# A change to a kernel

A Trainium2 kernel in raw Bass. Each change is traced through the code before it is run; then its result is given, and at the end why.

## The inputs

From the reference program:

~~~python
kernel_name = 'mk_prb_d2_jaxref_r8_1374e3'
~~~

The reference program's inputs, by name, type and shape:

~~~text
L0_attn_x: float32 [32, 256, 128]
L0_attn_W_qkv: float32 [128, 384]
L0_attn_W_out: float32 [128, 128]
L0_ffn_router_w: float32 [64, 128]
L0_ffn_e_bias: float32 [64]
L0_ffn_Wg: float32 [64, 128, 64]
L0_ffn_Wu: float32 [64, 128, 64]
L0_ffn_Wd: float32 [64, 64, 128]
L0_ffn_SWg: float32 [128, 128]
L0_ffn_SWu: float32 [128, 128]
L0_ffn_SWd: float32 [128, 128]
L1_attn_Wq: float32 [128, 128]
L1_attn_bq: float32 [128]
L1_attn_Wk: float32 [128, 128]
L1_attn_bk: float32 [128]
L1_attn_Wv: float32 [128, 128]
L1_attn_bv: float32 [128]
L1_attn_Wm1: float32 [256, 128]
L1_attn_bm1: float32 [128]
L1_attn_Wm2: float32 [128, 128]
L1_attn_bm2: float32 [128]
L1_attn_Wo: float32 [256, 128]
L1_attn_bo: float32 [128]
L1_ffn_gate_w: float32 [8, 128]
L1_ffn_w1: float32 [8, 256, 128]
L1_ffn_w2: float32 [8, 128, 256]
L1_ffn_w3: float32 [8, 256, 128]
~~~

## The kernel

This version passes the check below. Parts that the changes do not touch are left out, as marked.

~~~python
from contextlib import ExitStack
import concourse.bass as bass
import numpy as np
from concourse import mybir
FP32 = mybir.dt.float32
FP32R = mybir.dt.float32r
INT32 = mybir.dt.int32
ALU = mybir.AluOpType
ACT = mybir.ActivationFunctionType
AX = mybir.AxisListType.X
P = 128
SEQ = 256
TOKENS = 32 * SEQ
CHUNK = 512
ROWS = CHUNK // P
SEQS = CHUNK // SEQ
CHUNKS = TOKENS // CHUNK
HEADS, HEAD = 16, 8
ROPE_BASE = 500000.0
EXPERTS0, FF0, GROUPS0, TOP_GROUPS0, TOP0, SCALE0 = 64, 64, 8, 4, 8, 2.5
EXPERTS1, FF1, TOP1 = 8, 256, 2
WINDOW, TOP_KEYS = 4, 8
PAIRS0 = EXPERTS0 * FF0 // P
TILES0 = PAIRS0 + 1
HALVES1 = FF1 // P
PARTS1 = EXPERTS1 * HALVES1
FAR = -1.0e30
CHOSEN = -5.0e29
EPS_LN, EPS_DEN, EPS_W = 1e-5, 1e-6, 1e-20
KEYS = [(0, P), (P, SEQ)]
KEYCOLS = P + SEQ
STAGES_W = 4
RING = 4
LAG = 3
HBUFS = 4
TILES = CHUNKS * TILES0
BLOCKS1 = TOKENS * TOP1 // CHUNK + EXPERTS1 - 1
UNITS1 = BLOCKS1 * HALVES1
REGION = TOKENS
SPARE1 = EXPERTS1 - 1
SLOTS = EXPERTS1 * REGION + SPARE1 * CHUNK
KEY0 = 1 << 17
BUFS1 = 5
PROLOGUE_SPLITS = 22
SPLITS = TILES0 + PARTS1
ZERO_ROWS = 4096
# ... lines 47 to 49 left out
FINISH0 = [(2, "yT"), (3, "y_add")]
ROUTE0 = [(0, "stats0"), (2, "norm0"), (4, "xT0"), (5, "x_lo0"), (8, "logit0"), (12, "score_exp"), (13, "sigmoid0"), (14, "sigmoid1"),
          (15, "choice"), (16, "pair4"), (17, "pair2"), (18, "pair1"), (19, "gtop"), (20, "gstrike"), (21, "groups"), (22, "top8"),
          (23, "strike"), (24, "weigh"), (26, "coefT"), (27, "coef_lo")]
ROUTE1 = [(4, "stats1"), (6, "norm1"), (7, "xT1"), (8, "x_lo1"), (9, "logit1"), (10, "top1"), (12, "gate_exp"), (13, "softmax"), (14, "select"),
          (15, "rank"), (16, "key"), (17, "first2"), (18, "slot"), (19, "send0"), (20, "send1"), (21, "send2"), (22, "send3")]
ATTENTION1 = [(10, "q1"), (11, "k1"), (12, "s0"), (13, "s0_mask"), (13, "s1"), (14, "s1_mask"), (18, "top"), (19, "strike0"), (20, "strike1"),
              (21, "attend_exp"), (21, "v1"), (22, "near"), (23, "self"), (24, "sum0"), (24, "add1"), (25, "sum1"), (25, "add2"), (26, "add3"),
              (27, "add4"), (27, "p0"), (28, "p1"), (29, "mixa"), (30, "mixa_add"), (30, "mixl"), (31, "mixl_add")]
PREP1 = [(28, "w1"), (29, "fold"), (30, "fold_lo"), (31, "zero")]
TAKES = {"xT0": "x_lo0", "logit0": "score_exp", "coefT": "coef_lo", "kv0": "kv0", "kv1": "kv1", "kv2": "kv2", "kv3": "kv3",
         "q": "q_cos", "q_swap": "q_sin", "kvsum": "kvmask", "den": "den_inv", "num": "mix", "mixT": "mixT", "yT": "y_add", "fold": "fold_lo",
         "xT1": "x_lo1", "logit1": "top1", "rank": "key", "q1": "q1", "k1": "k1", "s0": "s0_mask", "s1": "s1_mask", "v1": "v1", "p0": "p0",
         "p1": "p1", "near": "near", "self": "add4", "mixa": "mixa_add", "mixl": "mixl_add", "xsT": "xs_lo", "ysT": "ys"}
def make_plan():
    plan = [[] for _ in range(TILES)]
    prologue = []
    n = 0
    for _, what in ROUTE0:
        prologue.append((what, 0))
        if n < PROLOGUE_SPLITS:
            prologue.append(("split", n))
            n += 1
    for g in range(TILES):
        c, j = divmod(g, TILES0)
        if n < SPLITS:
            plan[g].append(("split", n))
            n += 1
        steps = [(FINISH0, c - 1)] if c > 0 else []
        steps += [(ATTENTION0, c)]
        steps += [(ROUTE0, c + 1)] if c + 1 < CHUNKS else []
        steps += [(ROUTE1, c - 1), (ATTENTION1, c - 1)] if c > 0 else [(PREP1, 0)]
        plan[g] += [(what, key) for table, key in steps for at, what in table if at == j]
    tail = [(what, CHUNKS - 1) for _, what in FINISH0 + ROUTE1] + [("table", 0), ("xsT", 0), ("xs_lo", 0)]
    units = [[] for _ in range(UNITS1 + LAG + 3)]
    for u, steps in enumerate(units):
        t, f = divmod(u, HALVES1)
        if f == 0 and t >= 3 and t - 3 < BLOCKS1:
            steps.append(("ys", t - 3))
        if t + 1 < BLOCKS1:
            steps.append(("xs_lo" if f else "xsT", t + 1))
        if f == 1 and t >= 2 and t - 2 < BLOCKS1:
            steps.append(("ysT", t - 2))
        steps += [(what, CHUNKS - 1) for at, what in ATTENTION1 if at - 10 == u]
        if u == 30:
            steps.append(("rows", 0))
    used, count, held, free = {}, [0, 0], {}, [0, 1]
    for what, key in prologue + [s for steps in plan for s in steps] + tail + [s for steps in units for s in steps]:
        if what in TAKES:
            assert free, (what, key, held)
            b = free.pop(0)
            used[what, key] = (b, count[b])
            count[b] += 1
            held.setdefault((TAKES[what], key), []).append(b)
        free += held.pop((what, key), [])
    return prologue, plan, tail, units, used
def build_program(nc, x, ffn_w, att0_w, att0_f, att0_c, e_bias, att1_w, att1_f, att1_b, att1_c, common_c, out):
    ctx = ExitStack()
    with ctx:
        def sb(name, shape, dtype=FP32, within=ctx):
            return within.enter_context(nc.sbuf_tensor(name, [P] + list(shape), dtype))
        def sem(name):
            return ctx.enter_context(nc.semaphore(name))
        def dram(name, shape, dtype=FP32):
            return nc.dram_tensor(name, tuple(shape), dtype, kind="Internal").ap()
        slots_x, slots_y = dram("slots_x", [SLOTS, P]), dram("slots_y", [BLOCKS1 * CHUNK, P])
        x1_kept = dram("x1_kept", [CHUNKS, P, CHUNK])
        w_kept = dram("w_kept", [PARTS1, P, 2 * 2 * P])
        xres = sb("xres", [RING, ROWS, P])
        xnT = sb("xnT", [2, 2, CHUNK], FP32R)
        xnT1 = sb("xnT1", [2, CHUNK], FP32R)
        coefT = sb("coefT", [2, CHUNK], FP32R)
        coef = sb("coef", [ROWS, 2, EXPERTS0])
        silu_h = sb("silu_h", [HBUFS, CHUNK])
        yT = sb("yT", [CHUNK])
        rows0 = sb("rows0", [CHUNK])
        rows1 = sb("rows1", [CHUNK])
        mix_a = sb("mix_a", [CHUNK])
        k_low = mix_a
        common = sb("common", [3 * P + 64 + 8 + 16 + 64 + BLOCKS1])
        ident, neg_before, neg_ones, pick = common[:, 0:P], common[:, P:2 * P], common[:, 2 * P:3 * P], common[:, 3 * P:3 * P + 64]
        region0, steps16, upto8, numbers = (common[:, 3 * P + a:3 * P + b] for a, b in ((64, 72), (72, 88), (88, 152), (152, 152 + BLOCKS1)))
        w_out = sb("w_out", [P])
        pick_pair = sb("pick_pair", [2, 2, 64], FP32R)
        stats = sb("stats", [2, ROWS, 6])
        mean_var = sb("mean_var", [2, ROWS, 2])
        rstd = sb("rstd", [2, ROWS])
# ... lines 137 to 152 left out
        sfc = sb("sfc", [ROWS * EXPERTS0])
        struck = sb("struck", [ROWS * EXPERTS0])
        hi4, lo4 = (struck[:, n * P:(n + 1) * P].rearrange("p (g e) -> p g e", e=4) for n in range(2))
        hi2, mi2, lo2 = (coef[:, n].rearrange("p a b -> p (a b)").rearrange("p (g e) -> p g e", e=2)[:, 0:ROWS * GROUPS0] for n in range(3))
        g_a = sb("g_a", [ROWS, GROUPS0])
        g_top = sb("g_top", [ROWS, 8])
        g_four = sb("g_four", [ROWS, 8])
        g_m = sb("g_m", [ROWS, GROUPS0])
        best0 = sb("best0", [ROWS, 8])
        wsum0 = sb("wsum0", [ROWS])
# ... lines 163 to 166 left out
        b_q, b_k, b_v, b_m1, b_m2, b_o = (b1[:, n:n + 1] for n in range(6))
# ... lines 168 to 207 left out
        w_down = sb("w_down", [BUFS1, HALVES1, P])
# ... lines 209 to 220 left out
        PICKS = CHUNKS * ROWS * TOP1
        starts = sb("starts", [EXPERTS1])
        jump = sb("jump", [EXPERTS1])
        beyond = sb("beyond", [PICKS, EXPERTS1])
        moved = sb("moved", [PICKS])
        y_of = sb("y_of", [CHUNKS, ROWS, TOP1], INT32)
        raw0 = silu_h[:, :, :].rearrange("p a b -> p (a b)")[:, 0:4 * P + EXPERTS0]
        def bank(name):
            return ctx.enter_context(nc.psum_tensor(name, [P, CHUNK], FP32))
        ps_gate = [bank("ps_gate0"), bank("ps_gate1")]
        ps_up = [bank("ps_up0"), bank("ps_up1")]
        ps_coef = bank("ps_coef")
        ps_y = bank("ps_y")
        ps_side = [bank("ps_side0"), bank("ps_side1")]
        x_in = [sem(f"x_in{n}") for n in range(RING)]
        w_in = [sem(f"w_in{n}") for n in range(STAGES_W)]
        common_in, raw0_in, c0_in, w_out_in, bias0_in, w_dn_in = (sem(n) for n in ("common_in", "raw0_in", "c0_in", "w_out_in", "bias0_in", "w_dn_in"))
        raw1_in, causal_in, f1_in, b1_in = (sem(n) for n in ("raw1_in", "causal_in", "f1_in", "b1_in"))
        w_kept_out = [sem("w_kept_out0"), sem("w_kept_out1")]
        zero_out, x1_out, x1_in, sent, stored = (sem(n) for n in ("zero_out", "x1_out", "x1_in", "sent", "stored"))
        xs_in, wb_in, wd_in, ys_out = ([sem(f"{n}{b}") for b in range(BUFS1)] for n in ("xs_in", "wb_in", "wd_in", "ys_out"))
        yg_in = [sem(f"yg_in{n}") for n in range(RING)]
        pe_gate, pe_up, pe_coef, pe_down, pe_mix = (sem(n) for n in ("pe_gate", "pe_up", "pe_coef", "pe_down", "pe_mix"))
        act_silu, act_y = (sem(n) for n in ("act_silu", "act_y"))
        dve_h1, dve_h = (sem(n) for n in ("dve_h1", "dve_h"))
        pool_pick = sem("pool_pick")
        act_whi, dve_wlo = sem("act_whi"), sem("dve_wlo")
        side_done = [sem("side_done0"), sem("side_done1")]
        side_read = [sem("side_read0"), sem("side_read1")]
        dve_const, act_w0, dve_w0, pool_clear, pool_zero, act_w1, dve_w1, act_fold, dve_table = (
            sem(n) for n in ("dve_const", "act_w0", "dve_w0", "pool_clear", "pool_zero", "act_w1", "dve_w1", "act_fold", "dve_table"))
        dve_var, pool_rstd, act_norm, act_xhi = ([sem(f"{n}{layer}") for layer in range(2)] for n in ("dve_var", "pool_rstd", "act_norm", "act_xhi"))
        coef_rows, act_chi = sem("coef_rows"), sem("act_chi")
        dve_kparts, pool_krope, pool_kmin, pool_qrope, pool_qmin = (
            sem(n) for n in ("dve_kparts", "pool_krope", "pool_kmin", "pool_qrope", "pool_qmin"))
        act_kexp, act_qexp, act_qrelu, dve_kfeat, pool_qfeat, dve_mix = (
# ... lines 257 to 260 left out
        act_xshi, dve_out, dve_rows = sem("act_xshi"), sem("dve_out"), sem("dve_rows")
        dve_own = sem("dve_own")
        prologue, plan, tail, units, used = make_plan()
        def done(what, key):
            b, n = used[what, key]
            return side_done[b], n + 1
        def read(what, key):
            b, n = used[what, key]
            return side_read[b], n + 1
        def wait_bank(eng, what, key):
            b, n = used[what, key]
            if n > 0:
                eng.wait_ge(side_read[b], n)
            return ps_side[b]
        def side_bank(what, key):
            return ps_side[used[what, key][0]]
        def f32(ap):
            return ap.bitcast(FP32)
        def seqs(ap):
            return ap.rearrange("p (s t) -> p s t", s=SEQS)
        def by_row(ap):
            return ap.rearrange("p (r e) -> p r e", r=ROWS)
        def flat(ap):
            return ap.rearrange("p r d -> p (r d)")
        def tile_of(g):
            return divmod(g, TILES0)
        def scaled_before(g):
            c, j = tile_of(g)
            return c * PAIRS0 + j
        def scaled(g):
            return g < TILES and g % TILES0 < PAIRS0
# ... lines 292 to 296 left out
        ZEROS = EXPERTS1 * REGION // ZERO_ROWS
        def sync(eng):
            def load_weights(n):
                eng.dma_start(w_raw[:, n % STAGES_W], ffn_w[n, :, 0:2 * P].rearrange("p (k d) -> p k d", k=2)).then_inc(w_in[n % STAGES_W], 16)
            def load_x(c):
                eng.dma_start(xres[:, c % RING], x_rows[c]).then_inc(x_in[c % RING], 16)
            def clear(n):
                rows = slots_x[n * ZERO_ROWS:(n + 1) * ZERO_ROWS] if n < ZEROS else slots_x[EXPERTS1 * REGION:]
                m = ZERO_ROWS // CHUNK if n < ZEROS else SPARE1
                eng.dma_start(rows.rearrange("(p m r) d -> p m (r d)", p=P, m=m),
                              rows1[:, :].unsqueeze(1).to_broadcast([P, m, CHUNK])).then_inc(zero_out, 16)
# ... lines 308 to 313 left out
            for n in range(STAGES_W):
                load_weights(n)
            eng.dma_start(w_dn[:, :], ffn_w[0:TILES0, :, 2 * P:].rearrange("n p d -> p n d")).then_inc(w_dn_in, 16)
            for c in range(1, RING):
                load_x(c)
            eng.dma_start(raw1[:, :], att1_w).then_inc(raw1_in, 16)
            eng.dma_start(causal[:, :], att1_c).then_inc(causal_in, 16)
            eng.dma_start(f1[:, :], att1_f).then_inc(f1_in, 16)
            eng.dma_start(b1[:, :], att1_b).then_inc(b1_in, 16)
            eng.wait_ge(pool_clear, 1)
            cleared = 0
            for n in range(SPLITS):
                eng.wait_ge(dve_wlo, n + 1)
                if n + STAGES_W < SPLITS:
                    load_weights(n + STAGES_W)
                if n >= TILES0:
                    k = n - TILES0
                    eng.dma_start(w_kept[k].rearrange("p (a b d) -> p a b d", a=2, b=2), f32(w_split[:, k % 2])).then_inc(w_kept_out[k % 2], 16)
                if n >= 12 and n % 2 == 0 and cleared <= ZEROS:
                    clear(cleared)
                    cleared += 1
            while cleared <= ZEROS:
                clear(cleared)
                cleared += 1
            def keep_x1(c):
                eng.wait_ge(*read("mixl", c))
                eng.dma_start(x1_kept[c], flat(xres[:, c % RING])).then_inc(x1_out, 16)
            for c in range(CHUNKS - 1):
                keep_x1(c)
                if c + RING < CHUNKS:
                    eng.wait_ge(x1_out, 16 * (c + 1))
                    load_x(c + RING)
            first_blocks(eng)
            for t in range(BLOCKS1):
                if t + BUFS1 < BLOCKS1:
# ... lines 349 to 358 left out
        def load_block(eng, t):
            if t >= BUFS1:
                eng.wait_ge(pe_down, TILES + HALVES1 * (t - BUFS1 + 1))
                eng.wait_ge(*done("xsT", t - BUFS1))
            row = eng.value_load(block_row[0:1, t:t + 1], min_val=0, max_val=SLOTS - CHUNK)
            part = eng.value_load(block_w[0:1, t:t + 1], min_val=0, max_val=PARTS1 - HALVES1)
            eng.dma_start(xs[:, t % BUFS1], slots_x[bass.ds(row, CHUNK)].rearrange("(r p) d -> p r d", p=P)).then_inc(xs_in[t % BUFS1], 16)
            eng.dma_start(f32(w_block[:, t % BUFS1]).rearrange("p h a b d -> p h (a b d)"),
                          w_kept[bass.ds(part, HALVES1)].rearrange("h p d -> p h d")).then_inc(wb_in[t % BUFS1], 16)
            eng.dma_start(w_down[:, t % BUFS1], ffn1_w[bass.ds(part, HALVES1), :, 2 * P:].rearrange("h p d -> p h d")).then_inc(wd_in[t % BUFS1], 16)
        def first_blocks(eng):
            eng.wait_ge(dve_table, 1)
            eng.wait_ge(pe_down, TILES)
            eng.wait_ge(sent, 16 * TOP1 * ROWS * CHUNKS)
            for k in range(2):
                eng.wait_ge(w_kept_out[k], 16 * PARTS1 // 2)
            for t in range(BUFS1):
                load_block(eng, t)
        def store_block(eng, t):
            eng.wait_ge(*read("ysT", t))
            eng.dma_start(slots_y[t * CHUNK:(t + 1) * CHUNK].rearrange("(r p) d -> p r d", p=P), ys[:, t % BUFS1]).then_inc(ys_out[t % BUFS1], 16)
        def tensor(eng):
            def mm3(dst, w, m, start=True, stop=True):
                eng.matmul(dst, w[0], m[0], start=start, stop=False)
                eng.matmul(dst, w[1], m[0], start=False, stop=False)
                return eng.matmul(dst, w[0], m[1], start=False, stop=stop)
            def halves(key):
                return xnT[:, key % 2, 0], xnT[:, key % 2, 1]
            def halves1():
                return xnT1[:, 0], xnT1[:, 1]
            def row(both, r):
                return tuple(h[:, r * P:(r + 1) * P] for h in both)
            def w0_part(lo, hi):
                return w0[:, 0, lo:hi], w0[:, 1, lo:hi]
            def w1_part(n):
                return w1[:, 0, n * P:(n + 1) * P], w1[:, 1, n * P:(n + 1) * P]
            def transposes(ps, rows, n=ROWS):
                for r in range(n):
                    ins = eng.transpose(ps[:, r * P:(r + 1) * P], rows[:, r * P:(r + 1) * P], ident)
                return ins
            def first_products(g):
                c, j = tile_of(g)
                gu = w_gu[:, j]
                eng.wait_ge(*read("xT0", c))
                if c == 0:
                    eng.wait_ge(dve_wlo, j + 1)
                if g >= 2:
                    eng.wait_ge(act_silu, g - 1)
                mm3(ps_gate[g % 2][:, :], (gu[:, 0, 0], gu[:, 0, 1]), halves(c)).then_inc(pe_gate)
                if g >= 1:
                    broadcast_coef(g - 1)
                if g >= 2:
                    eng.wait_ge(dve_h1, g - 1)
                mm3(ps_up[g % 2][:, :], (gu[:, 1, 0], gu[:, 1, 1]), halves(c)).then_inc(pe_up)
            def broadcast_coef(g):
                c, j = tile_of(g)
                if not scaled(g):
                    return
                eng.wait_ge(*read("coefT", c))
                eng.wait_ge(pool_pick, scaled_before(g) + 1)
                if g > 0:
                    eng.wait_ge(dve_h, scaled_before(g))
                eng.matmul(ps_coef[:, :], pick_pair[:, j % 2].rearrange("p a b -> p (a b)"), coefT[:, c % 2], start=True, stop=True).then_inc(pe_coef)
            def h_ready(g):
                if scaled(g):
                    eng.wait_ge(dve_h, scaled_before(g) + 1)
                else:
                    eng.wait_ge(dve_h1, g + 1)
# ... lines 427 to 439 left out
            def first_of_unit(u):
                g = TILES + u
                t, f = divmod(u, HALVES1)
                w, xt = w_block[:, t % BUFS1, f], (xsT[:, t % 2, 0], xsT[:, t % 2, 1])
                eng.wait_ge(*read("xsT", t))
                eng.wait_ge(wb_in[t % BUFS1], 16 * (t // BUFS1 + 1))
                eng.wait_ge(act_silu, g - 1)
                mm3(ps_gate[g % 2][:, :], (w[:, 0, 0], w[:, 0, 1]), xt).then_inc(pe_gate)
                eng.wait_ge(dve_h1, g - 1)
                mm3(ps_up[g % 2][:, :], (w[:, 1, 0], w[:, 1, 1]), xt).then_inc(pe_up)
            def last_of_unit(u):
                g = TILES + u
                t, f = divmod(u, HALVES1)
                h_ready(g)
                eng.wait_ge(wd_in[t % BUFS1], 16 * (t // BUFS1 + 1))
                if f == 0:
                    if t == 1:
                        eng.wait_ge(dve_h, CHUNKS * PAIRS0)
                    eng.wait_ge(act_y, CHUNKS + max(t - 1, 0))
                eng.matmul((ps_y, ps_coef)[t % 2][:, :], w_down[:, t % BUFS1, f], silu_h[:, g % HBUFS],
                           start=f == 0, stop=f == HALVES1 - 1).then_inc(pe_down)
            def step(what, key):
                if what in TAKES:
# ... lines 463 to 477 left out
                elif what == "coefT":
                    eng.wait_ge(coef_rows, key + 1)
                    for r in range(ROWS):
                        ins = eng.transpose(ps[:, r * P:(r + 1) * P], coef[:, r].rearrange("p a b -> p (a b)"), ident)
                    ins.then_inc(signal)
                elif what == "yT":
                    eng.wait_ge(act_y, key + 1)
                    transposes(ps, yT).then_inc(signal)
                elif what in ("kv0", "kv1", "kv2", "kv3"):
                    eng.wait_ge(*read("xT0", key))
                    mm3(ps[:, 0:2 * P], row(halves(key), int(what[2])), w0_part(2 * P, 4 * P)).then_inc(signal)
                elif what == "q":
# ... lines 490 to 601 left out
        def vector(eng):
            own = [0]
            def keep(ins):
                own[0] += 1
                ins.then_inc(dve_own)
            def wait_own():
                eng.wait_ge(dve_own, own[0])
            def times_coef(g):
                if scaled(g):
                    s = g % HBUFS
                    eng.wait_ge(dve_h1, g + 1)
                    eng.wait_ge(pe_coef, scaled_before(g) + 1)
                    eng.tensor_tensor(silu_h[:, s], ps_coef[:, :], silu_h[:, s], ALU.mult).then_inc(dve_h)
            def times_up(g):
                s = g % HBUFS
                eng.wait_ge(act_silu, g + 1)
                eng.wait_ge(pe_up, g + 1)
                eng.tensor_tensor(silu_h[:, s], ps_up[g % 2][:, :], silu_h[:, s], ALU.mult).then_inc(dve_h1)
            def layer_stats(layer, c):
                for r in range(ROWS):
                    ins = eng.bn_stats(stats[:, layer, r], xres[:, c % RING, r])
                keep(ins)
                wait_own()
                for r in range(ROWS):
                    ins = eng.bn_aggr(mean_var[:, layer, r], stats[:, layer, r])
                keep(ins)
                wait_own()
                eng.tensor_scalar(rstd[:, layer], mean_var[:, layer, :, 1], EPS_LN, None, ALU.add)
                eng.tensor_scalar(shift[:, layer], mean_var[:, layer, :, 0], -1.0, None, ALU.mult).then_inc(dve_var[layer])
            def step(what, key):
# ... lines 632 to 650 left out
                    eng.tensor_tensor(xnT[:, c % 2, 1], side_bank("xT0", c)[:, :], f32(xnT[:, c % 2, 0]), ALU.subtract).then_inc(read("xT0", c)[0])
# ... lines 652 to 722 left out
                elif what == "weigh":
# ... lines 724 to 729 left out
                    wait_own()
                    keep(eng.reciprocal(wsum0[:, :], wsum0[:, :]))
                    wait_own()
                    for k in range(2):
                        ins = eng.scalar_tensor_tensor(coef[:, :, k], by_row(struck[:, :]), SCALE0,
                                                       wsum0[:, :].unsqueeze(2).to_broadcast([P, ROWS, EXPERTS0]), ALU.mult, ALU.mult)
                    ins.then_inc(coef_rows)
                elif what == "coef_lo":
                    eng.wait_ge(act_chi, c + 1)
                    eng.tensor_tensor(coefT[64:P, c % 2], side_bank("coefT", c)[64:P, :], f32(coefT[64:P, c % 2]), ALU.subtract).then_inc(
                        read("coefT", c)[0])
                elif what in ("kv0", "kv1", "kv2", "kv3"):
                    r = int(what[2])
                    half, ps = (r % 2) * P, side_bank(what, c)
# ... lines 744 to 789 left out
                    eng.tensor_tensor(flat(xres[:, c % RING]), side_bank("yT", c)[:, :], flat(xres[:, c % RING]), ALU.add).then_inc(read("yT", c)[0])
# ... lines 791 to 972 left out
            def combine(c):
                eng.wait_ge(yg_in[c % RING], 16 * TOP1 * ROWS * (c // RING + 1))
                for k in range(TOP1):
                    if k == 0:
                        wait_own()
                    for r in range(ROWS):
                        ins = eng.scalar_tensor_tensor(x1_back[:, c, r], yg[:, c % RING, r, k], gw[:, c, r, k:k + 1], x1_back[:, c, r],
                                                       ALU.mult, ALU.add)
                    if k == 0:
                        keep(ins)
                        wait_own()
                ins.then_inc(dve_out)
# ... lines 985 to 1012 left out
        def scalar(eng):
            def silu(g):
                s = g % HBUFS
                if g >= HBUFS:
                    eng.wait_ge(pe_down, g - HBUFS + 1)
                else:
                    eng.wait_ge(dve_w0, 1)
                eng.wait_ge(pe_gate, g + 1)
                eng.activation(silu_h[:, s], ps_gate[g % 2][:, :], ACT.Silu).then_inc(act_silu)
            def y_out(c):
                if c > 0:
                    eng.wait_ge(*done("yT", c - 1))
                eng.wait_ge(pe_down, (c + 1) * TILES0)
                eng.copy(yT[:, :], ps_y[:, :]).then_inc(act_y)
            def ys_out_of_bank(t):
                eng.wait_ge(*(done("ysT", t - 1) if t > 0 else done("yT", CHUNKS - 1)))
                eng.wait_ge(pe_down, TILES + HALVES1 * (t + 1))
                eng.activation(yT[:, :], (ps_y, ps_coef)[t % 2][:, :], ACT.Identity, bias=b_o).then_inc(act_y)
            def layer_norm(layer, c):
                rows = (rows0, rows1)[layer]
                eng.wait_ge(pool_rstd[layer], 2 * (c + 1))
                for r in range(ROWS):
                    ins = eng.activation(rows[:, r * P:(r + 1) * P], xres[:, c % RING, r], ACT.Identity, bias=shift[:, layer, r:r + 1],
                                         scale=rstd[:, layer, r:r + 1])
                ins.then_inc(act_norm[layer])
            def step(what, key):
# ... lines 1039 to 1072 left out
                elif what == "score_exp":
                    eng.wait_ge(*done("logit0", c))
                    if c > 0:
                        eng.wait_ge(coef_rows, c)
                    eng.activation(score0[:, :], side_bank("logit0", c)[:, 0:ROWS * EXPERTS0], ACT.Exp, scale=-1.0).then_inc(read("logit0", c)[0])
                elif what == "coefT":
                    eng.wait_ge(*done("coefT", c))
                    if c >= 2:
                        eng.wait_ge(pe_coef, (c - 1) * PAIRS0)
                    eng.copy(coefT[:, c % 2], side_bank("coefT", c)[:, :]).then_inc(act_chi)
                elif what in ("kv0", "kv1", "kv2", "kv3"):
                    r = int(what[2])
                    eng.wait_ge(dve_kparts, ROWS * c + r + 1)
                    eng.copy(v0[:, r, 0:P], side_bank(what, c)[:, P:2 * P]).then_inc(read(what, c)[0])
                elif what == "feat_exp":
                    eng.wait_ge(pool_kmin, c + 1)
# ... lines 1089 to 1168 left out
                for what, key in units[u]:
                    step(what, key)
        def gpsimd(eng):
            def pick_experts(g):
                j = g % TILES0
                if not scaled(g):
                    return
                n = scaled_before(g)
                eng.wait_ge(common_in, 16)
                if n >= 2:
                    eng.wait_ge(pe_coef, n - 1)
                eng.tensor_copy(pick_pair[:, j % 2], pick[:, 2 * j:2 * j + 2].unsqueeze(2).to_broadcast([P, 2, 64])).then_inc(pool_pick)
            def step(what, key):
                c = key
                if what in ("stats0", "stats1"):
                    layer = int(what[5])
                    if layer == 0 and c == 0:
                        eng.wait_ge(dve_const, 1)
                    eng.wait_ge(dve_var[layer], c + 1)
                    eng.tensor_tensor(rstd[:, layer], rstd[:, layer], minus_half[:, :], ALU.pow).then_inc(pool_rstd[layer])
                    eng.wait_ge(pool_rstd[layer], 2 * c + 1)
                    eng.tensor_tensor(shift[:, layer], shift[:, layer], rstd[:, layer], ALU.mult).then_inc(pool_rstd[layer])
                elif what == "k_rope":
                    eng.wait_ge(dve_kparts, ROWS * (c + 1))
                    eng.tensor_tensor(kf[:, :], kf[:, :], tmp0[:, :], ALU.add).then_inc(pool_krope)
                elif what == "q_swap":
                    eng.wait_ge(pool_krope, c + 1)
                    if c > 0:
                        eng.wait_ge(pe_mix, c)
                    eng.tensor_scalar(k_low[:, :], kf[:, :], 0.0, None, ALU.min).then_inc(pool_kmin)
                elif what == "q_sin":
                    eng.wait_ge(*read("q", c))
                    eng.wait_ge(*read("q_swap", c))
                    eng.tensor_tensor(qf[:, :], qf[:, :], tmp0[:, :], ALU.add).then_inc(pool_qrope)
                elif what == "q_min":
                    eng.wait_ge(pool_qrope, c + 1)
                    eng.tensor_scalar(tmp0[:, :], qf[:, :], 0.0, None, ALU.min).then_inc(pool_qmin)
                elif what == "q_feat":
                    eng.wait_ge(act_qrelu, c + 1)
                    eng.tensor_tensor(qf[:, :], qf[:, :], tmp0[:, :], ALU.add).then_inc(pool_qfeat)
                elif what == "zero":
                    eng.wait_ge(*done("fold", 0))
                    for k in range(2):
                        eng.wait_ge(w_kept_out[k], 16 * PARTS1 // 2)
                    eng.memset(near[:, :, 0:WINDOW], 0.0).then_inc(pool_zero)
                elif what in ("send0", "send1", "send2", "send3"):
                    r = int(what[4])
                    eng.wait_ge(dve_slot, c + 1)
                    eng.wait_ge(act_norm[1], c + 1)
                    eng.wait_ge(zero_out, 16 * (ZEROS + 1))
                    for k in range(TOP1):
                        eng.indirect_dma_start(slots_x, bass.IndirectOffsetOnAxis(slot_of[:, c, r, k:k + 1], 0), rows1[:, r * P:(r + 1) * P],
                                               None).then_inc(sent, 16)
                elif what in ("add2", "add3", "add4"):
                    k = int(what[3])
                    eng.wait_ge(act_msg, WINDOW * c + k)
                    if k > 2:
                        eng.wait_ge(pool_heard, 3 * c + k - 2)
                    eng.tensor_tensor(msg[:, 0], msg[:, 0], msg[:, 1 + k % 2], ALU.add).then_inc(pool_heard)
            def fetch(c):
                if c >= RING:
                    eng.wait_ge(dve_out, c - RING + 1)
                for r in range(ROWS):
                    for k in range(TOP1):
                        eng.indirect_dma_start(yg[:, c % RING, r, k], None, slots_y, bass.IndirectOffsetOnAxis(y_of[:, c, r, k:k + 1], 0)).then_inc(
                            yg_in[c % RING], 16)
            eng.memset(rows1[:, :], 0.0).then_inc(pool_clear)
            for what, key in prologue:
                step(what, key)
            pick_experts(0)
            for g in range(TILES):
                if g + 1 < TILES:
                    pick_experts(g + 1)
                for what, key in plan[g]:
                    step(what, key)
            for what, key in tail:
# ... lines 1245 to 1255 left out
        def _(eng):
            sync(eng)
        @block.tensor
        def _(eng):
            tensor(eng)
        @block.vector
        def _(eng):
            vector(eng)
        @block.scalar
        def _(eng):
            scalar(eng)
        @block.gpsimd
        def _(eng):
            gpsimd(eng)
def shape_constants():
    ident = np.eye(P, dtype=np.float32)
    pick = (np.arange(P)[:, None] % 64 == np.arange(64)[None, :]).astype(np.float32)
    neg_before = -(np.arange(P)[:, None] < np.arange(P)[None, :]).astype(np.float32)
    neg_ones = -np.ones((P, P), np.float32)
    region0 = KEY0 - REGION * np.arange(EXPERTS1)
    steps16 = CHUNK * np.arange(16)
    upto8 = (np.arange(EXPERTS1)[None, :] <= np.arange(EXPERTS1)[:, None]).reshape(-1)
    small = np.concatenate([region0, steps16, upto8, np.arange(BLOCKS1)]).astype(np.float32)
    common = np.concatenate([ident, neg_before, neg_ones, pick, np.broadcast_to(small, (P, small.size))], 1)
    head = np.arange(P) // HEAD
    same_head = (head[:, None] == head[None, :]).astype(np.float32)
    inv_freq = (np.float32(1.0) / np.float32(ROPE_BASE) ** (np.arange(0, HEAD, 2, dtype=np.float32) / np.float32(HEAD))).astype(np.float32)
    freqs = np.arange(SEQ, dtype=np.float32)[:, None] * inv_freq[None, :]
    angle = np.tile(np.concatenate([freqs, freqs], 1), (1, HEADS))
    cos, sin = np.cos(angle), np.sin(angle)
    sign = np.where(np.arange(P) % HEAD < HEAD // 2, -1.0, 1.0).astype(np.float32)
    sin = sin * sign[None, :]
    scale = np.float32(HEAD ** -0.5)
    by_row = lambda t: t.reshape(2, P, P).transpose(1, 0, 2).reshape(P, SEQ)
    att0 = np.concatenate([same_head, cos.T * scale, sin.T * scale, by_row(cos), by_row(sin),
                           (head[:, None] == np.arange(HEADS)[None, :]).astype(np.float32)], 1)
    tri = np.where(np.arange(P)[None, :] > np.arange(P)[:, None], FAR, 0.0)
    att1 = np.concatenate([tri, np.zeros((P, P)), tri], 1)
    return tuple(np.ascontiguousarray(t.astype(np.float32)) for t in (common, att0, att1))
def kernel(**inputs):
# ... lines 1296 to 1301 left out
    def paired(w):
        return w.reshape(pairs, 2, P, FF0).transpose(0, 2, 1, 3).reshape(pairs, P, P)
    tiles0 = cat([paired(a["L0_ffn_Wg"]), paired(a["L0_ffn_Wu"]), a["L0_ffn_Wd"].reshape(pairs, P, P)], 2)
    shared = cat([a["L0_ffn_SWg"], a["L0_ffn_SWu"], a["L0_ffn_SWd"]], 1)[None]
    def halves(w):
        return w.reshape(PARTS1, P, P).transpose(0, 2, 1)
# ... lines 1308 to 1324 left out
    args = [nc.dram_tensor(f"in_{k}", v.shape, mybir.dt.from_np(v.dtype), kind="ExternalInput").ap() for k, v in arrays.items()]
    out = nc.dram_tensor("out", (TOKENS, P), FP32, kind="ExternalOutput").ap()
# ... lines 1327 to 1330 left out
~~~

## The check

Each version is built for the chip and then run in the instruction-level simulator with its race detector on. The run must end, and the outputs must be finite and agree with the reference within bounds. A version can fail by a data race, a semaphore race, a deadlock, NaN or inf, wrong values, a read of memory that it has not written, or a refusal by the build. The simulator fills memory that was never written with NaN and refuses most reads of bytes that still belong to an earlier tile.

## Change 1, to the kernel above

~~~diff
--- before.py
+++ after.py
@@ -33,6 +33,9 @@
 RING = 4
 LAG = 3
 HBUFS = 4
+COEF_TILES = 4
+COEF_RING = 3
+COEF_LOADS = PAIRS0 // COEF_TILES
 TILES = CHUNKS * TILES0
 BLOCKS1 = TOKENS * TOP1 // CHUNK + EXPERTS1 - 1
 UNITS1 = BLOCKS1 * HALVES1
@@ -50,14 +53,14 @@
 FINISH0 = [(2, "yT"), (3, "y_add")]
 ROUTE0 = [(0, "stats0"), (2, "norm0"), (4, "xT0"), (5, "x_lo0"), (8, "logit0"), (12, "score_exp"), (13, "sigmoid0"), (14, "sigmoid1"),
           (15, "choice"), (16, "pair4"), (17, "pair2"), (18, "pair1"), (19, "gtop"), (20, "gstrike"), (21, "groups"), (22, "top8"),
-          (23, "strike"), (24, "weigh"), (26, "coefT"), (27, "coef_lo")]
+          (23, "strike"), (24, "weigh"), (26, "coefT")]
 ROUTE1 = [(4, "stats1"), (6, "norm1"), (7, "xT1"), (8, "x_lo1"), (9, "logit1"), (10, "top1"), (12, "gate_exp"), (13, "softmax"), (14, "select"),
           (15, "rank"), (16, "key"), (17, "first2"), (18, "slot"), (19, "send0"), (20, "send1"), (21, "send2"), (22, "send3")]
 ATTENTION1 = [(10, "q1"), (11, "k1"), (12, "s0"), (13, "s0_mask"), (13, "s1"), (14, "s1_mask"), (18, "top"), (19, "strike0"), (20, "strike1"),
               (21, "attend_exp"), (21, "v1"), (22, "near"), (23, "self"), (24, "sum0"), (24, "add1"), (25, "sum1"), (25, "add2"), (26, "add3"),
               (27, "add4"), (27, "p0"), (28, "p1"), (29, "mixa"), (30, "mixa_add"), (30, "mixl"), (31, "mixl_add")]
 PREP1 = [(28, "w1"), (29, "fold"), (30, "fold_lo"), (31, "zero")]
-TAKES = {"xT0": "x_lo0", "logit0": "score_exp", "coefT": "coef_lo", "kv0": "kv0", "kv1": "kv1", "kv2": "kv2", "kv3": "kv3",
+TAKES = {"xT0": "x_lo0", "logit0": "score_exp", "coefT": "coefT", "kv0": "kv0", "kv1": "kv1", "kv2": "kv2", "kv3": "kv3",
          "q": "q_cos", "q_swap": "q_sin", "kvsum": "kvmask", "den": "den_inv", "num": "mix", "mixT": "mixT", "yT": "y_add", "fold": "fold_lo",
          "xT1": "x_lo1", "logit1": "top1", "rank": "key", "q1": "q1", "k1": "k1", "s0": "s0_mask", "s1": "s1_mask", "v1": "v1", "p0": "p0",
          "p1": "p1", "near": "near", "self": "add4", "mixa": "mixa_add", "mixl": "mixl_add", "xsT": "xs_lo", "ysT": "ys"}
@@ -93,8 +96,10 @@
         steps += [(what, CHUNKS - 1) for at, what in ATTENTION1 if at - 10 == u]
         if u == 30:
             steps.append(("rows", 0))
-    used, count, held, free = {}, [0, 0], {}, [0, 1]
+    used, count, held, free = {}, [0, 0, 0], {}, [0, 1, 2]
     for what, key in prologue + [s for steps in plan for s in steps] + tail + [s for steps in units for s in steps]:
+        if (what, key) == tail[0]:
+            free.remove(2)
         if what in TAKES:
             assert free, (what, key, held)
             b = free.pop(0)
@@ -114,23 +119,24 @@
             return nc.dram_tensor(name, tuple(shape), dtype, kind="Internal").ap()
         slots_x, slots_y = dram("slots_x", [SLOTS, P]), dram("slots_y", [BLOCKS1 * CHUNK, P])
         x1_kept = dram("x1_kept", [CHUNKS, P, CHUNK])
+        coef_kept = dram("coef_kept", [CHUNKS, EXPERTS0, CHUNK])
         w_kept = dram("w_kept", [PARTS1, P, 2 * 2 * P])
         xres = sb("xres", [RING, ROWS, P])
         xnT = sb("xnT", [2, 2, CHUNK], FP32R)
         xnT1 = sb("xnT1", [2, CHUNK], FP32R)
-        coefT = sb("coefT", [2, CHUNK], FP32R)
-        coef = sb("coef", [ROWS, 2, EXPERTS0])
+        coef = sb("coef", [ROWS, EXPERTS0])
+        coefT = sb("coefT", [CHUNK])
+        coef_b = sb("coef_b", [COEF_RING, COEF_TILES, CHUNK])
         silu_h = sb("silu_h", [HBUFS, CHUNK])
         yT = sb("yT", [CHUNK])
         rows0 = sb("rows0", [CHUNK])
         rows1 = sb("rows1", [CHUNK])
         mix_a = sb("mix_a", [CHUNK])
         k_low = mix_a
-        common = sb("common", [3 * P + 64 + 8 + 16 + 64 + BLOCKS1])
-        ident, neg_before, neg_ones, pick = common[:, 0:P], common[:, P:2 * P], common[:, 2 * P:3 * P], common[:, 3 * P:3 * P + 64]
-        region0, steps16, upto8, numbers = (common[:, 3 * P + a:3 * P + b] for a, b in ((64, 72), (72, 88), (88, 152), (152, 152 + BLOCKS1)))
+        common = sb("common", [3 * P + 8 + 16 + 64 + BLOCKS1])
+        ident, neg_before, neg_ones = common[:, 0:P], common[:, P:2 * P], common[:, 2 * P:3 * P]
+        region0, steps16, upto8, numbers = (common[:, 3 * P + a:3 * P + b] for a, b in ((0, 8), (8, 24), (24, 88), (88, 88 + BLOCKS1)))
         w_out = sb("w_out", [P])
-        pick_pair = sb("pick_pair", [2, 2, 64], FP32R)
         stats = sb("stats", [2, ROWS, 6])
         mean_var = sb("mean_var", [2, ROWS, 2])
         rstd = sb("rstd", [2, ROWS])
@@ -153,7 +159,7 @@
         sfc = sb("sfc", [ROWS * EXPERTS0])
         struck = sb("struck", [ROWS * EXPERTS0])
         hi4, lo4 = (struck[:, n * P:(n + 1) * P].rearrange("p (g e) -> p g e", e=4) for n in range(2))
-        hi2, mi2, lo2 = (coef[:, n].rearrange("p a b -> p (a b)").rearrange("p (g e) -> p g e", e=2)[:, 0:ROWS * GROUPS0] for n in range(3))
+        hi2, mi2, lo2 = (coef[:, n].rearrange("p (g e) -> p g e", e=2) for n in range(3))
         g_a = sb("g_a", [ROWS, GROUPS0])
         g_top = sb("g_top", [ROWS, 8])
         g_four = sb("g_four", [ROWS, 8])
@@ -221,7 +227,7 @@
         PICKS = CHUNKS * ROWS * TOP1
         starts = sb("starts", [EXPERTS1])
         jump = sb("jump", [EXPERTS1])
-        beyond = sb("beyond", [PICKS, EXPERTS1])
+        beyond = coef_b[:, 0].rearrange("p t n -> p (t n)")[:, 0:PICKS * EXPERTS1].rearrange("p (n e) -> p n e", e=EXPERTS1)
         moved = sb("moved", [PICKS])
         y_of = sb("y_of", [CHUNKS, ROWS, TOP1], INT32)
         raw0 = silu_h[:, :, :].rearrange("p a b -> p (a b)")[:, 0:4 * P + EXPERTS0]
@@ -229,9 +235,9 @@
             return ctx.enter_context(nc.psum_tensor(name, [P, CHUNK], FP32))
         ps_gate = [bank("ps_gate0"), bank("ps_gate1")]
         ps_up = [bank("ps_up0"), bank("ps_up1")]
-        ps_coef = bank("ps_coef")
         ps_y = bank("ps_y")
-        ps_side = [bank("ps_side0"), bank("ps_side1")]
+        ps_side = [bank("ps_side0"), bank("ps_side1"), bank("ps_side2")]
+        ps_ys = [ps_y, ps_side[2]]
         x_in = [sem(f"x_in{n}") for n in range(RING)]
         w_in = [sem(f"w_in{n}") for n in range(STAGES_W)]
         common_in, raw0_in, c0_in, w_out_in, bias0_in, w_dn_in = (sem(n) for n in ("common_in", "raw0_in", "c0_in", "w_out_in", "bias0_in", "w_dn_in"))
@@ -240,17 +246,17 @@
         zero_out, x1_out, x1_in, sent, stored = (sem(n) for n in ("zero_out", "x1_out", "x1_in", "sent", "stored"))
         xs_in, wb_in, wd_in, ys_out = ([sem(f"{n}{b}") for b in range(BUFS1)] for n in ("xs_in", "wb_in", "wd_in", "ys_out"))
         yg_in = [sem(f"yg_in{n}") for n in range(RING)]
-        pe_gate, pe_up, pe_coef, pe_down, pe_mix = (sem(n) for n in ("pe_gate", "pe_up", "pe_coef", "pe_down", "pe_mix"))
+        pe_gate, pe_up, pe_down, pe_mix = (sem(n) for n in ("pe_gate", "pe_up", "pe_down", "pe_mix"))
         act_silu, act_y = (sem(n) for n in ("act_silu", "act_y"))
         dve_h1, dve_h = (sem(n) for n in ("dve_h1", "dve_h"))
-        pool_pick = sem("pool_pick")
+        coef_out, coef_in = sem("coef_out"), [sem(f"coef_in{n}") for n in range(COEF_RING)]
         act_whi, dve_wlo = sem("act_whi"), sem("dve_wlo")
-        side_done = [sem("side_done0"), sem("side_done1")]
-        side_read = [sem("side_read0"), sem("side_read1")]
+        side_done = [sem(f"side_done{n}") for n in range(3)]
+        side_read = [sem(f"side_read{n}") for n in range(3)]
         dve_const, act_w0, dve_w0, pool_clear, pool_zero, act_w1, dve_w1, act_fold, dve_table = (
             sem(n) for n in ("dve_const", "act_w0", "dve_w0", "pool_clear", "pool_zero", "act_w1", "dve_w1", "act_fold", "dve_table"))
         dve_var, pool_rstd, act_norm, act_xhi = ([sem(f"{n}{layer}") for layer in range(2)] for n in ("dve_var", "pool_rstd", "act_norm", "act_xhi"))
-        coef_rows, act_chi = sem("coef_rows"), sem("act_chi")
+        coef_rows = sem("coef_rows")
         dve_kparts, pool_krope, pool_kmin, pool_qrope, pool_qmin = (
             sem(n) for n in ("dve_kparts", "pool_krope", "pool_kmin", "pool_qrope", "pool_qmin"))
         act_kexp, act_qexp, act_qrelu, dve_kfeat, pool_qfeat, dve_mix = (
@@ -261,6 +267,7 @@
         act_xshi, dve_out, dve_rows = sem("act_xshi"), sem("dve_out"), sem("dve_rows")
         dve_own = sem("dve_own")
         prologue, plan, tail, units, used = make_plan()
+        last_read = max(n for b, n in used.values() if b == 2) + 1
         def done(what, key):
             b, n = used[what, key]
             return side_done[b], n + 1
@@ -320,8 +327,21 @@
             eng.dma_start(causal[:, :], att1_c).then_inc(causal_in, 16)
             eng.dma_start(f1[:, :], att1_f).then_inc(f1_in, 16)
             eng.dma_start(b1[:, :], att1_b).then_inc(b1_in, 16)
+            def keep_coef(c):
+                eng.wait_ge(*read("coefT", c))
+                eng.dma_start(coef_kept[c], coefT[0:EXPERTS0, :]).then_inc(coef_out, 16)
+                eng.wait_ge(coef_out, 16 * (c + 1))
+            def load_coef(c, k):
+                q = c * COEF_LOADS + k
+                if q >= COEF_RING:
+                    eng.wait_ge(dve_h, COEF_TILES * (q - COEF_RING + 1))
+                rows = coef_kept[c].rearrange("(t h) n -> h t n", h=2)
+                for h in range(2):
+                    eng.dma_start(coef_b[h * FF0:(h + 1) * FF0, q % COEF_RING],
+                                  rows[h, k * COEF_TILES:(k + 1) * COEF_TILES].partition_broadcast(FF0)).then_inc(coef_in[q % COEF_RING], 16)
             eng.wait_ge(pool_clear, 1)
-            cleared = 0
+            cleared = loaded = 0
+            early_splits = sum(what == "split" for what, _ in prologue)
             for n in range(SPLITS):
                 eng.wait_ge(dve_wlo, n + 1)
                 if n + STAGES_W < SPLITS:
@@ -329,20 +349,32 @@
                 if n >= TILES0:
                     k = n - TILES0
                     eng.dma_start(w_kept[k].rearrange("p (a b d) -> p a b d", a=2, b=2), f32(w_split[:, k % 2])).then_inc(w_kept_out[k % 2], 16)
+                if n == early_splits - 1:
+                    keep_coef(0)
+                while n >= early_splits - 1 and loaded < COEF_LOADS and n - early_splits >= COEF_TILES * (loaded - COEF_RING + 1) + 1:
+                    load_coef(0, loaded)
+                    loaded += 1
                 if n >= 12 and n % 2 == 0 and cleared <= ZEROS:
                     clear(cleared)
                     cleared += 1
+            assert loaded == COEF_LOADS
             while cleared <= ZEROS:
                 clear(cleared)
                 cleared += 1
             def keep_x1(c):
                 eng.wait_ge(*read("mixl", c))
                 eng.dma_start(x1_kept[c], flat(xres[:, c % RING])).then_inc(x1_out, 16)
-            for c in range(CHUNKS - 1):
-                keep_x1(c)
-                if c + RING < CHUNKS:
-                    eng.wait_ge(x1_out, 16 * (c + 1))
-                    load_x(c + RING)
+            for c in range(1, CHUNKS):
+                keep_coef(c)
+                load_coef(c, 0)
+                if c >= 2:
+                    keep_x1(c - 2)
+                    if c - 2 + RING < CHUNKS:
+                        eng.wait_ge(x1_out, 16 * (c - 1))
+                        load_x(c - 2 + RING)
+                for k in range(1, COEF_LOADS):
+                    load_coef(c, k)
+            keep_x1(CHUNKS - 2)
             first_blocks(eng)
             for t in range(BLOCKS1):
                 if t + BUFS1 < BLOCKS1:
@@ -405,20 +437,9 @@
                 if g >= 2:
                     eng.wait_ge(act_silu, g - 1)
                 mm3(ps_gate[g % 2][:, :], (gu[:, 0, 0], gu[:, 0, 1]), halves(c)).then_inc(pe_gate)
-                if g >= 1:
-                    broadcast_coef(g - 1)
                 if g >= 2:
                     eng.wait_ge(dve_h1, g - 1)
                 mm3(ps_up[g % 2][:, :], (gu[:, 1, 0], gu[:, 1, 1]), halves(c)).then_inc(pe_up)
-            def broadcast_coef(g):
-                c, j = tile_of(g)
-                if not scaled(g):
-                    return
-                eng.wait_ge(*read("coefT", c))
-                eng.wait_ge(pool_pick, scaled_before(g) + 1)
-                if g > 0:
-                    eng.wait_ge(dve_h, scaled_before(g))
-                eng.matmul(ps_coef[:, :], pick_pair[:, j % 2].rearrange("p a b -> p (a b)"), coefT[:, c % 2], start=True, stop=True).then_inc(pe_coef)
             def h_ready(g):
                 if scaled(g):
                     eng.wait_ge(dve_h, scaled_before(g) + 1)
@@ -454,9 +475,9 @@
                 eng.wait_ge(wd_in[t % BUFS1], 16 * (t // BUFS1 + 1))
                 if f == 0:
                     if t == 1:
-                        eng.wait_ge(dve_h, CHUNKS * PAIRS0)
+                        eng.wait_ge(side_read[2], last_read)
                     eng.wait_ge(act_y, CHUNKS + max(t - 1, 0))
-                eng.matmul((ps_y, ps_coef)[t % 2][:, :], w_down[:, t % BUFS1, f], silu_h[:, g % HBUFS],
+                eng.matmul(ps_ys[t % 2][:, :], w_down[:, t % BUFS1, f], silu_h[:, g % HBUFS],
                            start=f == 0, stop=f == HALVES1 - 1).then_inc(pe_down)
             def step(what, key):
                 if what in TAKES:
@@ -478,7 +499,7 @@
                 elif what == "coefT":
                     eng.wait_ge(coef_rows, key + 1)
                     for r in range(ROWS):
-                        ins = eng.transpose(ps[:, r * P:(r + 1) * P], coef[:, r].rearrange("p a b -> p (a b)"), ident)
+                        ins = eng.transpose(ps[0:EXPERTS0, r * P:(r + 1) * P], coef[:, r], ident)
                     ins.then_inc(signal)
                 elif what == "yT":
                     eng.wait_ge(act_y, key + 1)
@@ -609,9 +630,11 @@
             def times_coef(g):
                 if scaled(g):
                     s = g % HBUFS
+                    q, k = divmod(scaled_before(g), COEF_TILES)
                     eng.wait_ge(dve_h1, g + 1)
-                    eng.wait_ge(pe_coef, scaled_before(g) + 1)
-                    eng.tensor_tensor(silu_h[:, s], ps_coef[:, :], silu_h[:, s], ALU.mult).then_inc(dve_h)
+                    if k == 0:
+                        eng.wait_ge(coef_in[q % COEF_RING], 2 * 16 * (q // COEF_RING + 1))
+                    eng.tensor_tensor(silu_h[:, s], coef_b[:, q % COEF_RING, k], silu_h[:, s], ALU.mult).then_inc(dve_h)
             def times_up(g):
                 s = g % HBUFS
                 eng.wait_ge(act_silu, g + 1)
@@ -730,14 +753,8 @@
                     wait_own()
                     keep(eng.reciprocal(wsum0[:, :], wsum0[:, :]))
                     wait_own()
-                    for k in range(2):
-                        ins = eng.scalar_tensor_tensor(coef[:, :, k], by_row(struck[:, :]), SCALE0,
-                                                       wsum0[:, :].unsqueeze(2).to_broadcast([P, ROWS, EXPERTS0]), ALU.mult, ALU.mult)
-                    ins.then_inc(coef_rows)
-                elif what == "coef_lo":
-                    eng.wait_ge(act_chi, c + 1)
-                    eng.tensor_tensor(coefT[64:P, c % 2], side_bank("coefT", c)[64:P, :], f32(coefT[64:P, c % 2]), ALU.subtract).then_inc(
-                        read("coefT", c)[0])
+                    eng.scalar_tensor_tensor(coef[:, :, :], by_row(struck[:, :]), SCALE0,
+                                             wsum0[:, :].unsqueeze(2).to_broadcast([P, ROWS, EXPERTS0]), ALU.mult, ALU.mult).then_inc(coef_rows)
                 elif what in ("kv0", "kv1", "kv2", "kv3"):
                     r = int(what[2])
                     half, ps = (r % 2) * P, side_bank(what, c)
@@ -1027,7 +1044,7 @@
             def ys_out_of_bank(t):
                 eng.wait_ge(*(done("ysT", t - 1) if t > 0 else done("yT", CHUNKS - 1)))
                 eng.wait_ge(pe_down, TILES + HALVES1 * (t + 1))
-                eng.activation(yT[:, :], (ps_y, ps_coef)[t % 2][:, :], ACT.Identity, bias=b_o).then_inc(act_y)
+                eng.activation(yT[:, :], ps_ys[t % 2][:, :], ACT.Identity, bias=b_o).then_inc(act_y)
             def layer_norm(layer, c):
                 rows = (rows0, rows1)[layer]
                 eng.wait_ge(pool_rstd[layer], 2 * (c + 1))
@@ -1077,9 +1094,9 @@
                     eng.activation(score0[:, :], side_bank("logit0", c)[:, 0:ROWS * EXPERTS0], ACT.Exp, scale=-1.0).then_inc(read("logit0", c)[0])
                 elif what == "coefT":
                     eng.wait_ge(*done("coefT", c))
-                    if c >= 2:
-                        eng.wait_ge(pe_coef, (c - 1) * PAIRS0)
-                    eng.copy(coefT[:, c % 2], side_bank("coefT", c)[:, :]).then_inc(act_chi)
+                    if c > 0:
+                        eng.wait_ge(coef_out, 16 * c)
+                    eng.copy(coefT[0:EXPERTS0, :], side_bank("coefT", c)[0:EXPERTS0, :]).then_inc(read("coefT", c)[0])
                 elif what in ("kv0", "kv1", "kv2", "kv3"):
                     r = int(what[2])
                     eng.wait_ge(dve_kparts, ROWS * c + r + 1)
@@ -1169,15 +1186,6 @@
                 for what, key in units[u]:
                     step(what, key)
         def gpsimd(eng):
-            def pick_experts(g):
-                j = g % TILES0
-                if not scaled(g):
-                    return
-                n = scaled_before(g)
-                eng.wait_ge(common_in, 16)
-                if n >= 2:
-                    eng.wait_ge(pe_coef, n - 1)
-                eng.tensor_copy(pick_pair[:, j % 2], pick[:, 2 * j:2 * j + 2].unsqueeze(2).to_broadcast([P, 2, 64])).then_inc(pool_pick)
             def step(what, key):
                 c = key
                 if what in ("stats0", "stats1"):
@@ -1235,10 +1243,7 @@
             eng.memset(rows1[:, :], 0.0).then_inc(pool_clear)
             for what, key in prologue:
                 step(what, key)
-            pick_experts(0)
             for g in range(TILES):
-                if g + 1 < TILES:
-                    pick_experts(g + 1)
                 for what, key in plan[g]:
                     step(what, key)
             for what, key in tail:
@@ -1269,14 +1274,13 @@
             gpsimd(eng)
 def shape_constants():
     ident = np.eye(P, dtype=np.float32)
-    pick = (np.arange(P)[:, None] % 64 == np.arange(64)[None, :]).astype(np.float32)
     neg_before = -(np.arange(P)[:, None] < np.arange(P)[None, :]).astype(np.float32)
     neg_ones = -np.ones((P, P), np.float32)
     region0 = KEY0 - REGION * np.arange(EXPERTS1)
     steps16 = CHUNK * np.arange(16)
     upto8 = (np.arange(EXPERTS1)[None, :] <= np.arange(EXPERTS1)[:, None]).reshape(-1)
     small = np.concatenate([region0, steps16, upto8, np.arange(BLOCKS1)]).astype(np.float32)
-    common = np.concatenate([ident, neg_before, neg_ones, pick, np.broadcast_to(small, (P, small.size))], 1)
+    common = np.concatenate([ident, neg_before, neg_ones, np.broadcast_to(small, (P, small.size))], 1)
     head = np.arange(P) // HEAD
     same_head = (head[:, None] == head[None, :]).astype(np.float32)
     inv_freq = (np.float32(1.0) / np.float32(ROPE_BASE) ** (np.arange(0, HEAD, 2, dtype=np.float32) / np.float32(HEAD))).astype(np.float32)
~~~

### Trace

1. The diff, in order.
 - Constants: COEF_TILES=4, COEF_RING=3, COEF_LOADS=32/4=8.
 - Tables: "coef_lo" leaves ROUTE0, and "coefT" frees its own bank.
 - make_plan: three side banks, with bank 2 withdrawn at tail[0].
 - Buffers: DRAM coef_kept; coef becomes [4,64], coefT [512], coef_b [3,4,512]; pick and pick_pair go, common shrinks; hi2/mi2/lo2 are re-sliced; beyond aliases coef_b slot 0.
 - PSUM: ps_coef becomes ps_side2, shared through ps_ys.
 - Semaphores: pe_coef, pool_pick and act_chi go; coef_out, coef_in[3] and a third side_done/side_read come.
 - sync: keep_coef, load_coef, a rebuilt chunk loop.
 - tensor: broadcast_coef goes; the t==1 wait and the coefT transposes change.
 - vector: times_coef and weigh change. scalar: ys_out_of_bank and coefT change. gpsimd: pick_experts goes. Host: pick goes.

2. Plan. ROUTE0 now has 19 entries, so the prologue holds splits 0..18 and early_splits=19. SPLITS=33+16=49; split 19+g is in plan[g] up to g=29. `first_products` needs `dve_wlo, j + 1`, and split j is far ahead of tile j. `free.remove(2)` raises an error if bank 2 is held at ("yT",15). That key appears only in the tail, since the plan's FINISH0 has key at most 14. At the last plan tile the printed tables release: mixl is taken at 30 and freed by mixl_add at 31. ATTENTION0 is left out, so its last release is not visible. After removal, two banks remain, which is the number the tail and units had before.

3. Bank 2 handover. Does any side read overlap the ysT product matmul of t=1? Tensor waits `side_read[2], last_read` at t==1, where last_read is the greatest n on bank 2 plus one, which is every read. For t=3 the wait `act_y, CHUNKS + 2` = 18 counts 16 y_out copies plus blocks 0 and 1, so block 1 has left the bank. Tensor passed these waits in order. Closed.

4. coefT on Tensor: `ps[0:EXPERTS0, ...]`, input coef[:, r] = [128,64], ident [128,128], output [64,128]. Four of them fill 64 x 512 in one 2 KiB bank. Each later transpose clears bits, not data, as the Trainium skill's PSUM page says of first_mm, so the earlier columns remain. Scalar reads only partitions 0..63, the written ones.

5. Coefficient values. The rearrange "(t h) n -> h t n" makes row h,t expert 2t+h. `paired` places expert 2t+h at columns h*64..h*64+63 of tile t, and FF0=64 makes the destination partitions h*64. The broadcast source [4,512] becomes [64,4,512], the shape of the destination. The old pick matrix gave the same map. With the value no longer split into two float32r parts, nothing is lost.

6. Ring. Slot q%3 was last used by q-3, whose four multiplies are done at dve_h=4(q-2); the line waits exactly `COEF_TILES * (q - COEF_RING + 1)`. q=3 waits 4; q=64 waits 248; q=127 waits 500. Vector waits `2 * 16 * (q // COEF_RING + 1)`: q=0 needs 32, q=3 needs 64. Could one DMA's early parts of q=3 meet q=0's wait, the danger the Trainium skill's DMA page names for a shared semaphore? No: q=3 is issued only after dve_h reaches 4, which follows Vector's wait for all 32 of q=0. The two halves of one q share the count, but only their full total is awaited.

7. DRAM and coefT order. keep_coef waits Scalar's read increment, stores, then waits `coef_out, 16 * (c + 1)` before any load, so the read-after-write through coef_kept is ordered by a completion count. Scalar waits `coef_out, 16 * c` before overwriting coefT. The read increment for coefT cannot be confused with a later one, since the next taker of that bank waits for it in wait_bank.

8. Split loop on sync. At n=18: keep_coef(0), then -1 >= -7 and -1 >= -3 load q=0,1. q=2 comes at n=20, q=3 at n=24, and so on; q=7 at n=40, with q-waits 4,8,12,16,20. At n=24 Vector has reached plan[5], and dve_h=4 needs only tiles 0..3, using q=0. Raw weights up to split 28 have been requested by then. At n=40 the wait is for tile 19, using q=4 issued at n=28; raw weights up to 44 are requested, and the w_kept store for n=40 was issued before load_coef. Splits 41 and 42 therefore have their w_split buffers. Vector's exact lag is left out, but several tiles of slack remain. `assert loaded == COEF_LOADS` holds. Clears at even n from 12 to 44 number 17, which is ZEROS+1.

9. Chunk loop. c=1: coefT(1) at plan tile 26 of chunk 0, q=8 waits 24. c=2: load_coef(2,0), then keep_x1(0), which waits for mixl_add(0) at chunk 1, j=31; chunk 1's loads were all issued in the previous trip, so Vector can reach it. Then q=17 is issued before tile 4 of chunk 2 needs it. load_x(4) follows x1_out 16, and chunk 4's stats are a chunk away. c=15: keep_x1(13), loads to q=127, then keep_x1(14). No cycle; the x1 counts equal the old ones.

10. The removed coef_lo wait. Vector formerly waited act_chi, hence the transposes of coef. Does "pair2" of c+1 now overwrite coef while Tensor still reads it? Scalar runs `wait_ge(*done("coefT", c))` before its score_exp of c+1; Vector's sigmoid and choice for c+1 need score0, so they come after that wait. The sigmoid lines are left out, but their operand comes from that activation. The order survives.

11. Third bank and old chains. Tensor may run one more bank ahead, but it writes only PSUM, guarded per bank. An ordering of SBUF reuse that passed through a two-bank chain would weaken; printed ones (yT, k_low, score0, qf/tmp0) have explicit waits. The rest are in left-out step lines.

12. Aliases and space. beyond needs 128*8=1024 of 2048 elements in slot 0; its work comes in the "rows" step at unit 30, after q=126's multiplies on the same engine. common: 384+8+16+64+39 agrees with the host. hi2 views are 32 pairs of 2, as before. SBUF grows by 27648-11520=16128 bytes; the total cannot be formed because buffer lines are left out, so a refusal remains possible.

13. Weighing. No printed line gives a certain fault. The riskiest new access is the broadcast load into coef_b, closed by the dve_h wait in load_coef and the coef_in wait in times_coef. What remains are the space total and hidden chains. The forecast is a pass.

Verdict before the run: it passes the check (chance of passing: 80 in 100).

### Result

The version passed the check. It also gave the right result on a Trainium2 chip.

## Why change 1 passed

A near version deadlocked:

~~~text
DeadlockException: Deadlock detected!
simulate(): machine quiescent with 15 timeline(s) still parked — deadlock:
  Core 0: SP waits for DVE, DVE waits for SP.
  Core 0: SP is stuck at I-116 (DMACopy, kernel.py:307): dve_wlo (Sem162) is 20 and must be >= 21. DVE I-12683 (TensorTensor, kernel.py:661) would add 1, but comes 3 instructions after I-12678, where DVE is stuck; 28 more instructions would add to it.
  Core 0: DVE is stuck at I-12678 (TensorTensor, kernel.py:636): coef_in0 (Sem158) is 0 and must be >= 32. SP I-123 (DMACopy, kernel.py:340) would add 16, but comes 4 instructions after I-116, where SP is stuck; 85 more instructions would add to it.
[cut]
~~~

From that version to this one:

~~~diff
--- before.py
+++ after.py
@@ -342,4 +342,5 @@
             eng.wait_ge(pool_clear, 1)
             cleared = loaded = 0
+            early_splits = sum(what == "split" for what, _ in prologue)
             for n in range(SPLITS):
                 eng.wait_ge(dve_wlo, n + 1)
@@ -349,7 +350,7 @@
                     k = n - TILES0
                     eng.dma_start(w_kept[k].rearrange("p (a b d) -> p a b d", a=2, b=2), f32(w_split[:, k % 2])).then_inc(w_kept_out[k % 2], 16)
-                if n == PROLOGUE_SPLITS - 1:
+                if n == early_splits - 1:
                     keep_coef(0)
-                while n >= PROLOGUE_SPLITS - 1 and loaded < COEF_LOADS and n - PROLOGUE_SPLITS >= COEF_TILES * (loaded - COEF_RING + 1) + 1:
+                while n >= early_splits - 1 and loaded < COEF_LOADS and n - early_splits >= COEF_TILES * (loaded - COEF_RING + 1) + 1:
                     load_coef(0, loaded)
                     loaded += 1
~~~

It holds because sync loads the first coefficient rows as soon as the prologue's own splits are done. `make_plan` emits at most one split per ROUTE0 entry. Removing "coef_lo" leaves 19 entries, so the prologue makes 19 splits, below `PROLOGUE_SPLITS = 22`. `early_splits` counts them, and `if n == early_splits - 1` runs `keep_coef(0)` at n=18. Loads q=0 and q=1 follow in that trip, and q=2 at n=20.

The near version used 22, so `keep_coef(0)` stood at n=21. Sync first had to pass `eng.wait_ge(dve_wlo, n + 1)` at n=20, needing 21. Split 20 stands in plan[1]. Vector, with 20 splits done, was stuck at I-12678, likely the first `times_coef`, which waits for `coef_in0` 32 while it is 0. The counts fit: 28 further increments after split 20 are splits 21 to 48. Slot 0 receives 43 loads of two DMAs, 86 in all, so 85 follow I-123.

The deciding rule comes from the code and the message: a load must not stand behind a wait for work that its consumer does after using it. Later loads keep clear through `n - early_splits >= COEF_TILES * (loaded - COEF_RING + 1) + 1`: q=3 at n=24 waits for dve_h 4, which tiles 0 to 3 supply from q=0.

The trace in hindsight. The forecast was right. Step 8 decided it, on the count of 19 from step 2: it ran the split loop with the first loads at n=18 and followed the waits to n=40. 

The result settles the doubts left open: the left-out ATTENTION0 release in step 2, Vector's unseen lag in step 8 and the sigmoid lines in step 10 caused no failure in this run. The old two-bank chains of step 11 did not show a race. The space total of step 12 fits, the growth recounting to 27648 - 11520 = 16128 bytes. Steps 2, 8, 10, 11 and 12 leaned in part on left-out lines.

To carry over. When a change removes a table entry that also paces interleaved work, recount the items actually emitted before placing a load by a constant. Then check that the load does not stand behind a wait whose increment its consumer makes only after using it.
